# A change to a kernel

A Trainium2 kernel in Tile for eight cores. Each change is traced through the code before it is run; then its result is given, and at the end why.

## The inputs

From the reference program:

~~~python
kernel_name = 'mk_conv_preact_d2_conv_nchw192_1a3352'
~~~

The reference program's inputs, by name, type and shape, before any split over the cores:

~~~text
x: bfloat16 [32, 192, 56, 56]
L0_conv_W1: bfloat16 [256, 192]
L0_conv_b1: bfloat16 [256]
L0_conv_Wv: bfloat16 [256, 192]
L0_conv_bv: bfloat16 [256]
L0_conv_W2: bfloat16 [192, 256]
L0_conv_b2: bfloat16 [192]
L0_conv_alpha: bfloat16 [1]
L0_conv_beta: bfloat16 [1]
L1_conv_qkv_w: bfloat16 [576, 192]
L1_conv_qkv_b: bfloat16 [576]
L1_conv_proj_w: bfloat16 [192, 192]
L1_conv_proj_b: bfloat16 [192]
L1_conv_bias_table: bfloat16 [49, 6]
~~~

## The kernel

This version passes the check below. Parts that the changes do not touch are left out, as marked.

~~~python
import numpy as np
import concourse.bass as bass
import concourse.tile as tile
from concourse import mybir
from concourse.replica_groups import get_cc_xor_peer_info
F32 = mybir.dt.float32
BF = mybir.dt.bfloat16
AF = mybir.ActivationFunctionType
OP = mybir.AluOpType
AX = mybir.AxisListType
NI = 4
C = 192
HW = 56
PX = HW * HW
GROUPS = [list(range(8))]
def input_shard_spec():
    return {"x": (("core_a", "core_b", "hbm"), None, None, None)}
def yx(ap):
    return ap.rearrange("c (y x) -> c y x", x=HW)
class K:
    pass
def setup(k):
# ... lines 23 to 25 left out
    ident = cp.tile([128, 128], BF, name="ident")
# ... lines 27 to 29 left out
    G = cp.tile([96, 96], F32, name="G")
# ... lines 31 to 35 left out
    hm = cp.tile([128, 2, 4, 8, 4], BF, name="hm")
    nc.gpsimd.memset(hm[:], 0.0)
    hs = cp.tile([128, 2, 8], BF, name="hs")
    nc.gpsimd.memset(hs[:], 0.0)
    BO = cp.tile([128, 128], F32, name="BO")
# ... lines 41 to 48 left out
    ones = cp.tile([128, 32], BF, name="ones")
    nc.gpsimd.memset(ones[:], 1.0)
    k.ones = ones
    k.fill = k.wload.tile([128, 512], BF, name="fill")
    nc.vector.memset(k.fill[:], 0.0)
    k.ones128 = cp.tile([128, 1], BF, name="ones128")
    nc.gpsimd.memset(k.ones128[:], 1.0)
    left = cp.tile([112, 4], F32, name="left")
# ... lines 57 to 59 left out
    lr = cp.tile([112, 2], F32, name="lr")
    nc.vector.tensor_reduce(out=lr[:, 0:1], in_=left[:], axis=AX.X, op=OP.add)
    nc.vector.tensor_scalar(out=lr[:, 1:2], in0=lr[:, 0:1], scalar1=-1.0, scalar2=1.0, op0=OP.mult, op1=OP.add)
    PI = cp.tile([112, 7, 4], BF, name="PI")
# ... lines 64 to 68 left out
    k.PI = cp.tile([112, 7, 8, 4], BF, name="PIh")
    nc.gpsimd.tensor_copy(out=k.PI[:], in_=PI[:].unsqueeze(2).broadcast_to([112, 7, 8, 4]))
def setup_weights(k):
    nc, ins = k.nc, k.ins
    cp, ps, ident = k.const, k.ps0, k.ident
    def load_cast_col(name, dram_ap, shape):
        t = cp.tile(shape, BF, name=name + "_b")
        nc.sync.dma_start(out=t[:], in_=dram_ap)
        f = cp.tile(shape, F32, name=name)
        nc.vector.tensor_copy(out=f[:], in_=t[:])
        return f
    W1n = cp.tile([128, 2, 193], BF, name="W1n")
    nc.sync.dma_start(out=W1n[:, :, 0:192], in_=ins["L0_conv_W1"].rearrange("(t d) c -> d t c", t=2))
    with nc.allow_non_contiguous_dma(reason="bias columns"):
# ... lines 83 to 85 left out
        qb = cp.tile([128, 4], BF, name="qkb_b")
# ... lines 87 to 90 left out
        k.qkb = cp.tile([128, 4], F32, name="qkb")
        nc.vector.tensor_copy(out=k.qkb[:], in_=qb[:])
        k.pb = load_cast_col("pb", ins["L1_conv_proj_b"].rearrange("(t d) -> d t", t=2), [96, 2])
        ab = cp.tile([112, 2], BF, name="ab_b")
        nc.sync.dma_start(out=ab[:, 0:1], in_=ins["L0_conv_alpha"].unsqueeze(0).broadcast_to([112, 1]))
        nc.sync.dma_start(out=ab[:, 1:2], in_=ins["L0_conv_beta"].unsqueeze(0).broadcast_to([112, 1]))
        k.nab = cp.tile([112, 2], F32, name="nab")
# ... lines 98 to 100 left out
    def transposed(name, src, n_out, n_in, step, dst_p, dst_t, brow=None):
        nt = n_out // step
        nat = wl.tile([step, nt, n_in], BF, name=name + "_n")
        nc.sync.dma_start(out=nat[:], in_=src.rearrange("(t d) c -> d t c", t=nt))
        rows = dst_p + (1 if brow is not None else 0)
        T = cp.tile([rows, dst_t, n_out], BF, name=name)
        for ct in range(dst_t):
            for t0 in range(0, nt, 4):
                n = min(4, nt - t0)
                pt = ps.tile([dst_p, 4, step], BF, name="tp", tag="m")
# ... lines 111 to 113 left out
        if brow is not None:
            nc.sync.dma_start(out=T[dst_p:dst_p + 1, dst_t - 1, :], in_=brow.unsqueeze(0))
        return T
    k.W1T = transposed("W1T", ins["L0_conv_W1"], 256, 192, 128, 96, 2, ins["L0_conv_b1"])
    k.WvT = transposed("WvT", ins["L0_conv_Wv"], 256, 192, 128, 96, 2, ins["L0_conv_bv"])
    k.W2T = transposed("W2T", ins["L0_conv_W2"], 192, 256, 96, 128, 2)
    k.qkvT = transposed("qkvT", ins["L1_conv_qkv_w"], 576, 192, 96, 96, 2, ins["L1_conv_qkv_b"])
    k.wC = cp.tile([96, 2, 128], BF, name="wC")
    nc.vector.tensor_copy(out=k.wC[:, :, 0:64], in_=k.qkvT[0:96, :, 128:192])
    nc.vector.tensor_copy(out=k.wC[:, :, 64:128], in_=k.qkvT[0:96, :, 320:384])
    pn = wl.tile([96, 2, 192], BF, name="pw_n")
    nc.sync.dma_start(out=pn[:], in_=ins["L1_conv_proj_w"].rearrange("(t d) c -> d t c", t=2))
    k.pT = cp.tile([128, 2, 192], BF, name="pT")
    nc.vector.memset(k.pT[:], 0.0)
    for c, w in ((0, 128), (1, 64)):
        pt = ps.tile([128, 2, 96], BF, name="tp", tag="m")
# ... lines 130 to 132 left out
WIDE = 22
LV = 32
UROW = 14 * LV
CLS = [(4, 18), (1, 20), (1, 20), (0, 18)]
QX0 = [0, 11, 25, 38]
def setup_mask(k):
# ... lines 139 to 141 left out
    Te = k.Te = cp.tile([6, 49], F32, name="Te")
    nc.scalar.activation(out=Te[:], in_=Tn[:], func=AF.Exp)
    B = wl.tile([6, 7, 14, LV], BF, name="B")
    nc.gpsimd.memset(B[:], 0.0)
# ... lines 146 to 149 left out
    Z = wl.tile([6, UROW], BF, name="Z")
    nc.gpsimd.memset(Z[:], 0.0)
    n = 6 * 21 * UROW
    D = k.dram.tile([LV + n], BF, name="Dmask")
# ... lines 154 to 158 left out
    k.W = W = wl.tile([112, 14, 6, WIDE], BF, name="W")
# ... lines 160 to 164 left out
def split_mask(k):
    nc, cp, W = k.nc, k.const, k.W
    k.Mk = []
    for j in (0, 1, 3):
        e0, w = CLS[j]
        M = cp.tile([112, 6, 14, w], BF, name="Mk%d" % j)
        for h in range(6):
            if True:
                nc.gpsimd.tensor_copy(out=M[:, h], in_=W[:, :, h, e0:e0 + w])
        k.Mk.append(M)
    k.Mk = [k.Mk[0], k.Mk[1], k.Mk[1], k.Mk[2]]
def strip(s):
    return max(0, 8 * s - 3), min(HW, 8 * s + 5)
def krows(t):
    return max(0, 8 * t - 3), min(HW, 8 * t + 11)
def av_pieces(s):
    r0, r1 = strip(s)
    for t in (s - 1, s):
        if 0 <= t < 7:
            a, b = krows(t)
            a, b = max(a, r0), min(b, r1)
            for j in range(4):
                yield t, j, a, b
def setup_pad(k):
    nc = k.nc
    cp = k.const
    k.padr = {s: cp.tile([128, 2, strip(s)[1] - strip(s)[0], HW], BF, name="padr%d" % s) for s in (0, 7)}
    k.pade = cp.tile([128, 2, 2, 3], BF, name="pade")
    tot = cp.tile([128, 2], F32, name="padtot")
    ones = cp.tile([112, 32], BF, name="ones_late")
    nc.vector.memset(ones[:], 1.0)
    nc.vector.tensor_tensor(out=ones[0:96, 0:1], in0=k.mv, in1=k.mv, op=OP.is_equal)
    for ct in range(2):
        heads = [(32 * h, h) for h in range(4)] if ct == 0 else [(64, 4), (96, 5)]
# ... lines 199 to 203 left out
        for s in (3, 0, 7):
            r0, r1 = strip(s)
            den = k.psd.tile([128, r1 - r0, HW], F32, name="dpad", tag="d")
            for g, h in heads:
                first = True
                for t, j, a, b in av_pieces(s):
                    w = CLS[j][1]
                    q = QX0[j]
                    o = 8 * t - 3
                    nc.tensor.matmul(den[g:g + 32, a - r0:b - r0, q:q + w], lhsT=ones[:],
                                     rhs=k.Mk[j][:, h, a - o:b - o, :], start=first, stop=True, skip_group_check=True)
                    first = False
            if s == 3:
                nc.scalar.copy(out=tot[lo:, ct:ct + 1], in_=den[lo:, 4, 28:29])
            if s in (0, 7):
                nc.scalar.activation(out=k.padr[s][lo:, ct], in_=den[lo:], func=AF.Identity, scale=-1.0, bias=tot[lo:, ct:ct + 1])
            else:
                for e in range(2):
                    nc.scalar.activation(out=k.pade[lo:, ct, e, :], in_=den[lo:, 4, 53 * e:53 * e + 3], func=AF.Identity, scale=-1.0, bias=tot[lo:, ct:ct + 1])
def group_norm(k, x, xn, order):
    nc, sm = k.nc, k.small
    st = sm.tile([96, 2, 7, 6], F32, name="gst")
    mv = sm.tile([96, 2, 2], F32, name="gmv")
    for ct in range(2):
        for q in range(7):
            nc.vector.bn_stats(out=st[:, ct, q, :], in_=x[:, ct, 448 * q:448 * q + 448])
            yield
        nc.vector.bn_aggr(out=mv[:, ct, :], in_=st[:, ct])
        if ct == 0:
            k.mv = mv[:, 0, 0:1]
    me = sm.tile([96, 2, 2], F32, name="gme")
# ... lines 235 to 238 left out
    pg = k.b([96, 2, 2], F32, "pg")
    nc.tensor.matmul(pg[:].rearrange("p a b -> p (a b)"), lhsT=k.G[:], rhs=me[:].rearrange("p a b -> p (a b)"), start=True, stop=True)
    k.me = me[:, 0, 0:1]
    yield
    ge = sm.tile([96, 2, 2], F32, name="gge")
    nc.vector.tensor_copy(out=ge[:], in_=pg[:])
    va = sm.tile([96, 2], F32, name="gva")
# ... lines 246 to 249 left out
    rs = sm.tile([96, 2], F32, name="grs")
    nc.scalar.activation(out=rs[:], in_=va[:], func=AF.Ln)
    nc.scalar.activation(out=rs[:], in_=rs[:], func=AF.Exp, scale=-0.5)
    yield
    nb = sm.tile([96, 2], F32, name="gnb")
# ... lines 255 to 258 left out
    for ct in range(2):
        for dst, src in order(xn[0:96, ct, :], x[:, ct, :]):
            if k.starting and n % 2 == 0:
                nc.vector.tensor_scalar(out=dst, in0=src, scalar1=rs[:, ct:ct + 1], scalar2=nb[:, ct:ct + 1], op0=OP.mult, op1=OP.add)
            elif k.starting and n % 4 == 1:
                nc.scalar.activation(out=dst, in_=src, func=AF.Identity, scale=rs[:, ct:ct + 1], bias=nb[:, ct:ct + 1])
            else:
                nc.gpsimd.tensor_scalar(out=dst, in0=src, scalar1=rs[:, ct:ct + 1], scalar2=nb[:, ct:ct + 1], op0=OP.mult, op1=OP.add)
            n += 1
            yield
    k.st = st
def warm_up(k, after, n, cols=512):
    p, w = after.shape
    k.nc.vector.tensor_copy(out=k.fill[0:p, 0:w], in_=after)
    o = k.b([128, 512], F32, "warm")
    for _ in range(n):
        k.nc.tensor.matmul(o[:, 0:cols], lhsT=k.ident[:], rhs=k.fill[:, 0:cols], start=True, stop=True)
def region_order(xn, x):
    v = xn.rearrange("c (j r y x) -> c j r y x", r=4, y=4, x=28)
    for r in range(4):
        ry, rx = r // 2, r % 2
        yield v[:, :, r], yx(x)[:, 28 * ry:28 * ry + 28, 28 * rx:28 * rx + 28].rearrange("c (j y) x -> c j y x", y=4)
def block_order(xn, x):
    v = xn.rearrange("c (t j y x) -> c t j y x", j=4, y=8, x=14)
    for j in range(4):
        yield v[:, :, j], x.rearrange("c (t y x) -> c t y x", y=8, x=HW)[:, :, :, 14 * j:14 * j + 14]
def load(k, i):
    x = k.xp.tile([96, 2, PX], BF, name="x")
    src = k.ins["x"][i].rearrange("(t c) h w -> c t (h w)", t=2)
    for ct in range(2):
        k.nc.sync.dma_start(out=x[:, ct, :], in_=src[:, ct, :])
    return x
def split_hi_lo(k, src, hi, lo):
    k.nc.vector.tensor_copy(out=hi, in_=src)
    k.nc.vector.tensor_sub(out=lo, in0=src, in1=hi)
def together(*gens):
    gens = list(gens)
    while gens:
        for g in list(gens):
            if next(g, gens) is gens:
                gens.remove(g)
            else:
                yield
def layer0(k, i, x, xn):
    nc, sm = k.nc, k.small
    yield from group_norm(k, x, xn, region_order)
    def chunk(ct, r, j):
        p = 97 if ct else 96
        return xn[0:p, ct, 448 * j + 112 * r:448 * j + 112 * r + 112]
    k.phase = ""
    xT = k.xT
# ... lines 310 to 320 left out
    def gather_T(lhs, alloc):
        o = alloc([128, 193], F32, "gT")
        for r in range(4):
            for j in range(7):
                nc.tensor.matmul(o[32 * r:32 * r + 32, :], lhsT=lhs(j, r), rhs=xT[:, j, r, 0:193], start=(j == 0), stop=(j == 6))
        return o
    def back(src, dst, alloc):
        o = alloc([97, 2, 128], BF, "bk")
        nc.tensor.transpose(o[0:96, 0, :], src[:, 0:96], k.ident[:])
        nc.tensor.transpose(o[0:97, 1, :], src[:, 96:193], k.ident[:])
        yield
        nc.vector.tensor_copy(out=dst[0:96, 0, :], in_=o[0:96, 0, :])
        nc.vector.tensor_copy(out=dst[0:97, 1, :], in_=o[0:97, 1, :])
        yield
    C2 = sm.tile([97, 2, 4, 2, 32], BF, name="C2")
    poolf = sm.tile([128, 193], F32, name="poolf")
    rn = sm.tile([112, 7, 4, 8], F32, name="rn")
    def proj_d(W, rhs, n, name, alloc):
        o = alloc([128, 2, n], F32, name)
        for dt in range(2):
            for ct in range(2):
                w = 97 if ct else 96
                nc.tensor.matmul(o[:, dt, :], lhsT=W[0:w, ct, 128 * dt:128 * dt + 128], rhs=rhs[0:w, ct, :], start=(ct == 0), stop=(ct == 1))
        return o
    def norms():
        for j in range(7):
            sq = k.sqp.tile([128, 2, 448], BF, name="sq")
            for dt in range(2):
                o = k.b([128, 448], F32, "xq")
                if k.starting and dt == 0 and j < 3:
                    nc.tensor.matmul(o[:], lhsT=k.ident[:], rhs=k.fill[:, 0:448], start=True, stop=True)
                for ct in range(2):
                    nc.tensor.matmul(o[:], lhsT=k.W1T[0:96, ct, 128 * dt:128 * dt + 128], rhs=xn[0:96, ct, 448 * j:448 * j + 448], start=(ct == 0), stop=(ct == 1))
                yield
                nc.scalar.activation(out=sq[:, dt, :], in_=o[:], func=AF.Square, bias=k.b1[:, dt:dt + 1])
                yield
            ssq = k.b([112, 4, 8], F32, "ssq")
# ... lines 358 to 362 left out
    def centers():
        pp = gather_T(lambda j, r: k.PI[:, j].rearrange("p h m -> p (h m)"), k.c)
        yield
        nc.vector.tensor_scalar(out=poolf[:], in0=pp[:], scalar1=1.0 / 196, scalar2=None, op0=OP.mult)
        poolb = sm.tile([128, 193], BF, name="poolb", tag="tb")
        nc.vector.tensor_copy(out=poolb[:], in_=poolf[:])
        yield
        poolh = sm.tile([97, 2, 128], BF, name="poolh", tag="th")
        yield from back(poolb, poolh, k.c)
        pool = poolh[:].rearrange("p t (r h m) -> p t r h m", r=4, h=8)[:, :, :, 0, :]
        cq = proj_d(k.W1T, pool, 16, "cq", k.c)
        yield
        cqs = sm.tile([128, 2, 16], F32, name="cqs")
        nc.vector.tensor_copy(out=cqs[:], in_=cq[:])
        csq = sm.tile([128, 2, 16], F32, name="csq")
        nc.vector.tensor_mul(out=csq[:], in0=cqs[:], in1=cqs[:])
        yield
        cnp = k.c([128, 32], F32, "cnp")
        nc.tensor.matmul(cnp[:], lhsT=k.BO[:], rhs=csq[:].rearrange("p a b -> p (a b)"), start=True, stop=True)
        yield
        cr = sm.tile([128, 32], F32, name="cr")
        nc.vector.tensor_scalar(out=cr[:], in0=cnp[:], scalar1=1e-24, scalar2=None, op0=OP.max)
        yield
        nc.scalar.activation(out=cr[:], in_=cr[:], func=AF.Ln, scale=65536.0)
        nc.scalar.activation(out=cr[:], in_=cr[:], func=AF.Exp, scale=-0.5, bias=k.l256[:])
        yield
        cn = sm.tile([128, 2, 16], F32, name="cn")
        nc.vector.tensor_mul(out=cn[:].rearrange("p a b -> p (a b)"), in0=cqs[:].rearrange("p a b -> p (a b)"), in1=cr[:])
        cb = sm.tile([128, 2, 4, 8, 4], F32, name="cb")
# ... lines 392 to 395 left out
        ch = sm.tile([128, 2, 128], BF, name="ch", tag="c1")
        cl = sm.tile([128, 2, 128], BF, name="cl")
# ... lines 398 to 415 left out
    rn = rn[:].rearrange("p j r h -> p (j r h)")
    nc.scalar.activation(out=rn, in_=rn, func=AF.Ln, scale=65536.0)
    nc.scalar.activation(out=rn, in_=rn, func=AF.Exp, scale=-0.5, bias=k.l256[0:112])
    yield
    k.phase = ""
    sg = k.simp.tile([112, 224, 4], F32, name="sg")
    mx = sm.tile([112, 224], F32, name="mx")
    eqt = k.simp.tile([128, 896], BF, name="eqt", tag="e")
    mk = k.simp.tile([112, 224, 4], BF, name="mk")
    acc = sm.tile([112, 224], BF, name="acc")
    sim = k.simp.tile([112, 7, 4, 32], BF, name="sim")
    def assign(a, b):
        s = sg[:, a:b, :]
        sf = s.rearrange("p a m -> p (a m)")
        nc.scalar.activation(out=sf, in_=sf, func=AF.Exp, scale=k.nab[:, 0:1], bias=k.nab[:, 1:2])
        yield
        nc.vector.tensor_scalar(out=sf, in0=sf, scalar1=1e19, scalar2=1.0, op0=OP.min, op1=OP.add)
        yield
        nc.scalar.activation(out=sf, in_=sf, func=AF.Ln)
        nc.scalar.activation(out=sf, in_=sf, func=AF.Exp, scale=-1.0)
        yield
        nc.vector.tensor_reduce(out=mx[:, a:b], in_=s, axis=AX.X, op=OP.max)
# ... lines 438 to 451 left out
    for j0, j1 in ((0, 2), (2, 4), (4, 6), (6, 7)):
        S = k.b([112, j1 - j0, 4, 2, 32], F32, "S0")
# ... lines 454 to 474 left out
    yield
    pa = gather_T(lambda j, r: sim[:, j, r, :], k.b)
    yield
    agb = sm.tile([128, 193], BF, name="agb", tag="tb")
    nc.vector.tensor_add(out=agb[:], in0=pa[:], in1=poolf[:])
    yield
    ag = sm.tile([97, 2, 128], BF, name="ag", tag="th")
    yield from back(agb, ag, k.b)
    pn = k.b([128, 1], F32, "pn")
    for j in range(7):
        nc.tensor.matmul(pn[:], lhsT=mkv[:, j, :], rhs=k.ones[0:112, 0:1], start=(j == 0), stop=(j == 6))
    yield
    rc = sm.tile([128, 1], F32, name="rc")
# ... lines 488 to 492 left out
    avm = sm.tile([128, 2, 128], BF, name="avm", tag="c1")
# ... lines 494 to 504 left out
    simt = k.simp.tile([128, 896], BF, name="simt", tag="e")
# ... lines 506 to 516 left out
    for ct in range(2):
        for ry, j0, j1, rx in ((a, b, c, d) for a in range(2) for b, c in ((0, 4), (4, 7)) for d in range(2)):
# ... lines 519 to 523 left out
            o = k.b([96, n, 28], F32, "o0")
            nc.tensor.matmul(o[:].rearrange("p a b -> p (a b)"), lhsT=k.Zr[:, r, 96 * ct:96 * ct + 96], rhs=simT[:, j0:j1].rearrange("p a b -> p (a b)"), start=True, stop=not act)
            if act:
                nc.tensor.matmul(o[:], lhsT=k.ident[0:96, 0:96], rhs=xv, start=False, stop=True)
            yield
            if act:
                nc.scalar.activation(out=xv, in_=o[:], func=AF.Identity, bias=k.b2[:, ct:ct + 1])
            else:
                nc.vector.scalar_tensor_tensor(out=xv, in0=o[:], scalar=k.b2[:, ct:ct + 1], in1=xv, op0=OP.add, op1=OP.add)
            yield
def background(k):
    for i in range(NI):
        xn = k.xn[(2 * i) % 3]
        k.phase = "dve"
# ... lines 538 to 540 left out
        for _ in group_norm(k, k.xs[i], xn, block_order):
            if saves:
                ct, q = saves.pop(0)
                dst = k.X1[:, ct, 64 * i + 8 * q:64 * i + 8 * q + 8, :].rearrange("p y x -> p (y x)")
                k.nc.sync.dma_start(out=dst, in_=k.xs[i][:, ct, 448 * q:448 * q + 448])
# ... lines 546 to 549 left out
def on_act(k):
    k.turn += {"act": 0.1, "dve": 0.9, "dve2": 0.9, "mid": 0.5, "": 0.5}[k.phase]
    if k.turn >= 1:
        k.turn -= 1
        return True
    return False
def qkv_uses(k, i, qk=(), v=()):
    nc = k.nc
    xn = k.xn[(2 * i + 1) % 3]
    def use(w, t, evs, raster=False):
        box = []
        def mm():
            o = k.f([128, 448], F32, "qkp")
            box.append(o)
            for ct in range(2):
                rhs = xn[0:96, ct, 448 * t:448 * t + 448]
                d = o[:]
                if raster:
                    rhs = rhs.rearrange("c (j y x) -> c y j x", j=4, x=14)
                    d = d.rearrange("c (y j x) -> c y j x", j=4, x=14)
                nc.tensor.matmul(d, lhsT=w(ct), rhs=rhs, start=(ct == 0), stop=(ct == 1))
        def ev():
            for e in evs:
                e(box[0])
        return mm, ev
    def act_bias(dst, p, c, shape=None):
        def e(o):
            src = o[p] if shape is None else shape(o[p])
            if on_act(k):
                nc.scalar.activation(out=dst, in_=src, func=AF.Identity, bias=k.qkb[p, c:c + 1])
            else:
                nc.vector.tensor_scalar(out=dst, in0=src, scalar1=k.qkb[p, c:c + 1], scalar2=None, op0=OP.add)
        return e
    vec_bias = act_bias
    full, lo, hi = slice(0, 128), slice(0, 64), slice(64, 128)
    def spread(kt, kz, heads, c):
        def e(o):
            for h in heads:
                g = 32 * (h % 4)
                s = g + (64 if c else 0)
                nc.sync.dma_start(out=kz[g:g + 32, h, :], in_=kt[s:s + 32, c, :])
        return e
    def q_c(t):
        dst = k.qC[lo, 448 * t:448 * t + 448].rearrange("c (y j x) -> c y j x", j=4, x=14)
        return act_bias(dst, lo, 2, lambda o: o.rearrange("c (j y x) -> c y j x", j=4, x=14))
    for t in qk:
        kt = k.kp.tile([128, 2, 448], BF, name="kt")
        kz = k.kz[k.nkz % 3]
        k.nkz += 1
        k.kt[i, t] = kz
        yield use(lambda ct: k.qkvT[0:96, ct, 192:320], t, [vec_bias(kt[:, 0, :], full, 1), spread(kt, kz, range(4), 0)])
        yield use(lambda ct: k.wC[:, ct, :], t, [q_c(t), vec_bias(kt[hi, 1, :], hi, 2), spread(kt, kz, (4, 5), 1)])
        yield use(lambda ct: k.qkvT[0:96, ct, 0:128], t, [act_bias(k.qA[:, 448 * t:448 * t + 448], full, 0)], True)
    for t in v:
        V = k.Vp.tile([112, 4, 192], BF, name="V")
        k.V[i, t] = V
        for j0 in (0, 2):
            box = []
            def mm(j0=j0, box=box):
                o = k.f([112, 2, 192], F32, "vp")
                box.append(o)
                for jj in range(2):
                    j = j0 + jj
                    for ct in range(2):
                        w = 97 if ct else 96
                        kb = xn[0:w, ct, 448 * t + 112 * j:448 * t + 112 * j + 112]
                        nc.tensor.matmul(o[:, jj, :], lhsT=kb, rhs=k.qkvT[0:w, ct, 384:576], start=(ct == 0), stop=(ct == 1))
            def ev(j0=j0, box=box, V=V):
                if not on_act(k):
                    nc.vector.tensor_copy(out=V[:, j0:j0 + 2, :], in_=box[0][:])
                else:
                    nc.scalar.copy(out=V[:, j0:j0 + 2, :], in_=box[0][:])
            yield mm, ev
SCALE = 32 ** -0.5
def av_steps(k, i, s, fq):
    nc = k.nc
    r0, r1 = strip(s)
    R = r1 - r0
    n = R * HW
    x = k.xs[i]
    st = {}
    pieces = list(av_pieces(s))
    flat = lambda t: t.rearrange("p a b -> p (a b)")
    def pads(dst, ct):
        if s in (0, 7):
            nc.tensor.matmul(flat(dst[:]), lhsT=k.ident[:], rhs=flat(k.padr[s][:, ct]), start=True, stop=True, skip_group_check=True)
        else:
            for e in range(2):
                nc.tensor.matmul(dst[:, :, 53 * e:53 * e + 3], lhsT=k.ident[:], rhs=k.pade[:, ct, e, :].unsqueeze(1).broadcast_to([128, R, 3]), start=(e == 0), stop=True, skip_group_check=True)
    def piece(m, half):
        t, j, a, b = pieces[m]
        k.mask(i, t, j)
        w = CLS[j][1]
        q0 = QX0[j]
        base = krows(t)[0]
        P = k.P[i, t, j]
        V = k.V[i, t]
        heads = range(4) if half == 0 else (4, 5)
        for h in heads:
            g = 32 * (h if half == 0 else h - 4)
            rhs = P[:, h, (a - base) * w:(b - base) * w]
            nc.tensor.matmul(st["num"][g:g + 32, a - r0:b - r0, q0:q0 + w], lhsT=V[:, j, 32 * h:32 * h + 32], rhs=rhs,
                             start=(m == 0 and half == 0), stop=True, skip_group_check=True)
        for h in heads:
            g = 32 * (h if half == 0 else h - 2)
            rhs = P[:, h, (a - base) * w:(b - base) * w]
            nc.tensor.matmul(st["den"][g:g + 32, a - r0:b - r0, q0:q0 + w], lhsT=k.ones[0:112, :], rhs=rhs, start=False, stop=True, skip_group_check=True)
    def begin_a():
        st["den"] = k.nd([128, R, HW], "den")
        st["num"] = k.nd([128, R, HW], "num")
        st["at"] = k.at[k.nat % 2]
        k.nat += 1
        pads(st["den"], 0)
    def begin_b():
        st["den"] = st["num"] = k.nd([128, R, HW], "numden")
        pads(st["den"], 1)
    def rcp_a():
        rd = st["rd"] = k.rdp.tile([128, 448], F32, name="rd")
        nc.scalar.activation(out=rd[:, 0:n], in_=flat(st["den"][:]), func=AF.Ln)
        nc.scalar.activation(out=rd[:, 0:n], in_=rd[:, 0:n], func=AF.Exp, scale=-1.0, accum_out=k.es[:, 336 + 8 * i + s:337 + 8 * i + s])
    def rcp_b():
        rd = st["rd"] = k.rdp.tile([128, 448], F32, name="rd")
        nc.scalar.activation(out=rd[0:64, 0:n], in_=flat(st["den"][64:128]), func=AF.Ln)
        nc.scalar.activation(out=rd[0:64, 0:n], in_=rd[0:64, 0:n], func=AF.Exp, scale=-1.0, accum_out=k.es[0:64, 368 + 8 * i + s:369 + 8 * i + s])
    def mul(half):
        p = slice(0, 64 if half else 128)
        nc.vector.tensor_mul(out=st["at"][p, half, 0:n], in0=flat(st["num"][p]), in1=st["rd"][p, 0:n])
    def proj(co):
        box = []
        def mm():
            o = k.f([96, 448], F32, "pr")
            box.append(o)
            for ct in range(2):
                nc.tensor.matmul(o[:, 0:n], lhsT=k.pT[:, ct, 96 * co:96 * co + 96], rhs=st["at"][:, ct, 0:n], start=(ct == 0), stop=(ct == 1))
        def ev():
            xv = x[:, co, r0 * HW:r1 * HW]
            nc.vector.scalar_tensor_tensor(out=xv, in0=box[0][:, 0:n], scalar=k.pb[:, co:co + 1], in1=xv, op0=OP.add, op1=OP.add)
            if co == 1:
                k.strip_done(i, s)
        return mm, ev
    def finish():
        mul(1)
        fq.append(proj(0))
        fq.append(proj(1))
    def burst(half, m0):
        def e():
            if m0 == 0:
                (begin_b if half else begin_a)()
            for m in range(m0, min(m0 + 4, len(pieces))):
                piece(m, half)
        return e
    A = [burst(0, m) for m in range(0, len(pieces), 4)]
    B = [burst(1, m) for m in range(0, len(pieces), 4)]
    return [None] + A + [None, rcp_a, lambda: mul(0)] + B + [None, rcp_b, finish]
def attention(k):
    nc = k.nc
    slots = [(i, t, j, hp) for i in range(NI) for t in range(7) for j in range(4) for hp in range(3)]
    N = len(slots)
    fq, av = [], []
    pend = []
    later = []
    masked = set()
    S = {}
    k.P, k.V, k.kt = {}, {}, {}
    k.nat = 0
    def fstep():
        if pend:
            pend.pop()()
        if fq:
            mm, ev = fq.pop(0)
            mm()
            pend.append(ev)
    def fflush():
        while pend or fq:
            fstep()
    def emit_s(n):
# ... lines 726 to 729 left out
        if hp == 0:
            k.P[i, t, j] = k.Pp.tile([112, 6, 14 * w], BF, name="P", tag="P%d" % w)
        S[n] = k.ps_s.tile([112, 2, 512], F32, name="S")
        q = (k.qA if hp < 2 else k.qC)[:]
        for hh in range(2):
            kb = k.kt[i, t][:, 2 * hp + hh, 112 * j:112 * j + 112]
            qb = yx(q)[:, a:b, QX0[j]:QX0[j] + w]
            nc.tensor.matmul(S[n][:, hh, 0:m], lhsT=kb, rhs=qb, start=True, stop=True)
    def emit_exp(n):
        i, t, j, hp = slots[n]
        a, b = krows(t)
        m = (b - a) * CLS[j][1]
        nc.scalar.activation(out=k.P[i, t, j][:, 2 * hp:2 * hp + 2, 0:m], in_=S.pop(n)[:, :, 0:m], func=AF.Exp, scale=SCALE, accum_out=k.es[0:112, n:n + 1])
    def mask(i, t, j):
        if (i, t, j) in masked:
            return
        masked.add((i, t, j))
        a, b = krows(t)
        o = a - (8 * t - 3)
        P = k.P[i, t, j]
        m = (b - a) * CLS[j][1]
        mk = k.Mk[j][:, :, o:o + b - a, :].rearrange("p h b e -> p h (b e)")
        eng = nc.gpsimd if i < NI - 1 and j in (1, 2) and (j == 1 or t not in (0, 6)) else nc.vector
        eng.tensor_tensor(out=P[:, :, 0:m], in0=P[:, :, 0:m], in1=mk, op=OP.mult)
    k.mask = mask
    def strip_done(i, s):
        cuts = k.cuts(i)
        if s in cuts:
            c = cuts.index(s)
            r0 = strip(cuts[c - 1])[1] if c else 0
            later.append([8 if i < NI - 1 else 6 if s in (4, 5) else 2, lambda: send(k, i, r0, strip(s)[1], later)])
    k.strip_done = strip_done
    fq += qkv_uses(k, 0, (0, 1), (0,))
    fflush()
    hold = k.small.tile([96, 1], F32, name="ghold")
    nc.gpsimd.tensor_tensor(out=hold[:], in0=k.st[:, 1, 6, 0:1], in1=k.qA[0:96, 0:1], op=OP.mult)
    steps_done = 0
    emit_s(0)
    for n in range(N):
        i, t, j, hp = slots[n]
        pos = n % 12
        if pos == 0:
            av += av_steps(k, i, t - 1, fq) if t else (av_steps(k, i - 1, 6, fq) + av_steps(k, i - 1, 7, fq) if i else [])
            total = len(av)
            gone = 0
            if t < 6:
                fq += qkv_uses(k, i, (t + 2,) if t < 5 else (), (t + 1,))
            elif i + 1 < NI:
                while k.ready < i + 2:
                    next(k.bg)
                fq += qkv_uses(k, i + 1, (0, 1), (0,))
        if pos == 11:
            while len(fq) > 2 or (pend and fq):
                fstep()
        if n + 1 < N:
            if pos == 11 and (slots[n + 1][0], slots[n + 1][1]) not in k.kt:
                fflush()
            emit_s(n + 1)
        emit_exp(n)
        if hp == 1 and n > 2:
            pi, pt, pj, _ = slots[n - 2]
            mask(pi, pt, pj)
        fstep()
        want = total * (pos + 1) // 12
        while gone < want:
            one = av.pop(0)
            gone += 1
            if one:
                one()
        if len(fq) > 10 - pos:
            fstep()
        goal = NB * ((n + 1) / 66 if n < 66 else 1 + (n - 65) / 84)
        while steps_done < goal:
            steps_done += 1
            if next(k.bg, "end") == "end":
                steps_done = 1e9
        run_later(later, 1)
    for s in (6, 7):
        for one in av_steps(k, NI - 1, s, fq):
            if one:
                one()
        fflush()
    while later:
        run_later(later, 1)
NB = 188
LEAD = 50
def run_later(later, n):
    for one in list(later):
        one[0] -= n
        if one[0] <= 0:
            later.remove(one)
            one[1]()
def pieces_of_image(k, i):
    r0 = 0
    for s in k.cuts(i):
        yield i, r0, strip(s)[1]
        r0 = strip(s)[1]
def send(k, i, r0, r1, later):
    nc = k.nc
    every, sem = k.every[i, r0]
    if i == NI - 1 and r0 >= strip(4)[0]:
        if r0 >= strip(6)[0]:
            k.final.append((i, r0, r1))
        else:
            send_to_first(k, [(i, r0, r1)])
            later.append([4, lambda: store_pieces(k, [(i, r0, r1)])])
        return
    inc = k.cc.remote_dma_broadcast_einops(every[:], k.xs[i][:, :, r0 * HW:r1 * HW], remote_sem=sem, repeat="R p t f -> S R t p f")
    k.cc.wait_inc(sem, inc, acquire=[every[:]])
    def store():
        out = k.out.rearrange("(r i) c h w -> i r c (h w)", i=NI)[i]
        nc.sync.dma_start(out=out[:, :, r0 * HW:r1 * HW], in_=every[:].rearrange("r t p f -> r (t p) f"), cond=k.first)
    later.append([10 if i < NI - 1 else 3, store])
    if r1 == HW and i + 3 < NI:
        later.append([24, lambda: k.xs.append(load(k, i + 3))])
def send_to_first(k, pcs):
    nc, cc = k.nc, k.cc
    for arm in k.tc.SwitchCoreId([mybir.EngineType.Pool], n=128):
# ... lines 848 to 850 left out
        for i, r0, r1 in pcs:
            every, sem = k.every[i, r0]
            for ct in range(2):
                cc.remote_dma(every[rank, ct], k.xs[i][:, ct, r0 * HW:r1 * HW], remote_sem=sem, pid=to.peer_pid,
                              routing_id=to.peer_routing_id, dma_engine_mask=to.peer_dma_mask)
        if rank == 0:
# ... lines 857 to 860 left out
def store_pieces(k, pcs):
    nc = k.nc
    for i, r0, r1 in pcs:
        every, sem = k.every[i, r0]
        out = k.out.rearrange("(r i) c h w -> i r c (h w)", i=NI)[i]
        nc.sync.dma_start(out=out[:, :, r0 * HW:r1 * HW], in_=every[:].rearrange("r t p f -> r (t p) f"), cond=k.first)
LIMIT = 2.0 ** 50
def check_range(k):
# ... lines 869 to 875 left out
    n = k.small.tile([128, 1], F32, name="okn")
    nc.vector.tensor_reduce(out=n[:], in_=k.oks[:], axis=AX.X, op=OP.add)
    nb = k.small.tile([128, 2], BF, name="okb")
    nc.vector.tensor_copy(out=nb[:, 0:1], in_=n[:])
    nc.vector.tensor_copy(out=nb[:, 1:2], in_=n[:])
    o = k.f([1, 2], F32, "okp")
    nc.tensor.matmul(o[:], lhsT=k.ones128[:], rhs=nb[:], start=True, stop=True)
    c = k.small.tile([1, 1], mybir.dt.int32, name="okc")
    nc.vector.tensor_copy(out=c[:], in_=o[0:1, 0:1])
    return nc.values_load(c[0:1, 0:1], min_val=0, max_val=1024)
def raster_order(xn, x):
    yield xn, x
def guarded(k):
    from contextlib import ExitStack
    nc, tc, ins = k.nc, k.tc, k.ins
    PS = bass.MemoryType.PSUM
    with ExitStack() as es:
        pool = lambda name, bufs, **kw: es.enter_context(tc.tile_pool(name=name, bufs=bufs, **kw))
        cp = pool("g_const", 1)
        tmp = tc.tile_pool(name="g_tmp", bufs=1)
        tp = tmp.__enter__()
        pp = pool("g_ps", 1, space=PS)
        k.b = lambda shape, dt, name: pp.tile(shape, dt, name=name, tag="gn")
        WW = 62
        XP = k.dram.tile([97, 2, 64 * NI + 8, WW], BF, name="g_xp")
        Y = k.dram.tile([96, 2, 64 * NI, HW], BF, name="g_y")
        T = tp.tile([6, 49], BF, name="g_T")
        nc.sync.dma_start(out=T[:], in_=ins["L1_conv_bias_table"].rearrange("i h -> h i"))
        B = tp.tile([6, 21, 14, LV], BF, name="g_B")
# ... lines 905 to 910 left out
        D = k.dram.tile([LV + n], BF, name="g_D")
        nc.sync.dma_start(out=D[0:LV].unsqueeze(0), in_=B[0:1, 0, 0, :])
        nc.sync.dma_start(out=D[LV:LV + n].rearrange("(u h f) -> h u f", h=6, u=21), in_=B[:].rearrange("h u c v -> h u (c v)"))
        M = cp.tile([112, 14, 6, 20], BF, name="g_M")
# ... lines 915 to 918 left out
        z = tp.tile([97, 34 * WW], BF, name="g_z")
        nc.vector.memset(z[:], 0.0)
        rows = 64 * NI + 8
        for ct in range(2):
            for r in range(0, rows, 33):
                m = min(33, rows - r)
                nc.sync.dma_start(out=XP[:, ct, r:r + m, :].rearrange("p y x -> p (y x)"), in_=z[:, 0:m * WW])
        for i in range(NI):
            for ct in range(2):
                nc.sync.dma_start(out=k.X1[:, ct, 64 * i + HW:64 * i + 64, :].rearrange("p y x -> p (y x)"), in_=z[0:96, 0:8 * HW])
        tmp.__exit__(None, None, None)
        fp = pool("g_work", 1)
        x = k.xp.tile([96, 2, PX], BF, name="x")
        xn = k.xn[0]
        for i in range(NI):
            nc.sync.dma_start(out=x[:], in_=k.X1[:, :, 64 * i:64 * i + HW, :].rearrange("p t y x -> p t (y x)"))
            for _ in group_norm(k, x, xn, raster_order):
                pass
            for ct in range(2):
                w = 97 if ct else 96
                nc.sync.dma_start(out=XP[0:w, ct, 64 * i + 3:64 * i + 3 + HW, 3:3 + HW], in_=yx(xn[0:w, ct, :]))
        with tc.For_i(0, 8 * 8 * NI, 8) as r:
            for j in range(4):
                xw = fp.tile([97, 2, 14, 20], BF, name="g_xw")
                x1 = fp.tile([96, 2, 8, 14], BF, name="g_x1")
                xq = fp.tile([97, 2, 8, 14], BF, name="g_xq")
# ... lines 945 to 949 left out
                q = fp.tile([96, 2, 112], BF, name="g_q")
                kk = fp.tile([96, 2, 280], BF, name="g_k")
                for dst, src, c0, m in ((q, xq, 0, 112), (kk, xw, 192, 280)):
                    o = pp.tile([96, 2, 512], F32, name="g_qk", tag="qk")
# ... lines 954 to 958 left out
                V = fp.tile([100, 3, 192], BF, name="g_V")
                for c in range(3):
                    n = 100 if c < 2 else 80
                    o = pp.tile([100, 192], F32, name="g_v", tag="gn")
# ... lines 963 to 966 left out
                at = fp.tile([128, 2, 112], BF, name="g_at")
                nc.vector.memset(at[64:128, 1], 0.0)
                for h in range(6):
                    g, p = h // 3, 32 * (h % 3)
                    S = pp.tile([112, 14, 20], F32, name="g_S", tag="S")
                    nc.tensor.matmul(S[:].rearrange("p a b -> p (a b)"), lhsT=q[p:p + 32, g, :], rhs=kk[p:p + 32, g, :], start=True, stop=True)
                    l = fp.tile([112, 14, 20], F32, name="g_l")
                    nc.vector.scalar_tensor_tensor(out=l[:], in0=S[:], scalar=SCALE, in1=M[:, :, h, :], op0=OP.mult, op1=OP.add)
                    lf = l[:].rearrange("p a b -> p (a b)")
                    mx = fp.tile([112, 1], F32, name="g_mx")
# ... lines 977 to 979 left out
                    e = fp.tile([112, 280], F32, name="g_e")
                    den = fp.tile([112, 1], F32, name="g_den")
                    nc.scalar.activation(out=e[:], in_=lf, func=AF.Exp, accum_out=den[:])
                    nc.vector.reciprocal(out=den[:], in_=den[:])
                    P = fp.tile([112, 280], BF, name="g_P")
                    nc.vector.tensor_scalar(out=P[:], in0=e[:], scalar1=den[:, 0:1], scalar2=None, op0=OP.mult)
                    pt = pp.tile([100, 3, 112], BF, name="g_pt", tag="pt")
                    PT = fp.tile([100, 3, 112], BF, name="g_PT")
# ... lines 988 to 992 left out
                    O = pp.tile([32, 112], F32, name="g_O", tag="O")
                    for c in range(3):
                        n = 100 if c < 2 else 80
                        nc.tensor.matmul(O[:], lhsT=V[0:n, c, 32 * h:32 * h + 32], rhs=PT[0:n, c, :], start=(c == 0), stop=(c == 2))
                    nc.scalar.copy(out=at[p:p + 32, g, :], in_=O[:])
                y = fp.tile([96, 2, 8, 14], BF, name="g_yb")
                for co in range(2):
                    o = pp.tile([96, 8, 14], F32, name="g_pr", tag="gn")
                    for ct in range(2):
                        nc.tensor.matmul(o[:].rearrange("p a b -> p (a b)"), lhsT=k.pT[:, ct, 96 * co:96 * co + 96], rhs=at[:, ct, :], start=(ct == 0), stop=(ct == 1))
                    nc.vector.scalar_tensor_tensor(out=y[:, co], in0=o[:], scalar=k.pb[:, co:co + 1], in1=x1[:, co], op0=OP.add, op1=OP.add)
                    nc.sync.dma_start(out=Y[:, co, bass.ds(r, 8), 14 * j:14 * j + 14], in_=y[:, co])
        ev = [k.dram.tile([8, 2, 96, PX], BF, name="g_ev%d" % i) for i in range(NI)]
        with tc.collective(replica_groups=GROUPS, shared_outs=[t[:] for t in ev], sems=NI) as cc:
            for i in range(NI):
                inc = cc.remote_dma_broadcast_einops(ev[i][:], Y[:, :, 64 * i:64 * i + HW, :].rearrange("p t y x -> p t (y x)"), remote_sem=cc.sems[i], repeat="R p t f -> S R t p f")
                cc.wait_inc(cc.sems[i], inc, acquire=[ev[i][:]])
        out = k.out.rearrange("(r i) c h w -> i r c (h w)", i=NI)
        for i in range(NI):
            nc.sync.dma_start(out=out[i], in_=ev[i][:].rearrange("r t p f -> r (t p) f"), cond=k.first)
def kernel(tc: tile.TileContext, ins: dict, outs: list) -> None:
    from contextlib import ExitStack
    k = K()
    k.tc, k.nc, k.ins, k.out = tc, tc.nc, {n: v[tuple(slice(None) for _ in v.shape)] for n, v in ins.items()}, outs[0]
    nc = k.nc
    PS = bass.MemoryType.PSUM
    k.cuts = lambda i: [1, 2, 3, 4, 5, 7] if i < NI - 1 else [1, 2, 3, 4, 5, 6, 7]
    k.first = nc.sync.partition_id() == 0
    with ExitStack() as es:
        es.enter_context(nc.allow_low_precision(reason="bf16 operands, float32 sums"))
        es.enter_context(nc.allow_non_contiguous_dma(reason="image rows"))
        pool = lambda name, bufs, **kw: es.enter_context(tc.tile_pool(name=name, bufs=bufs, **kw))
        nc.scalar.preload_act_table_set("natural_log_exp_and_others")
        k.dram = pool("dram", 1, space=bass.MemoryType.DRAM)
        k.const = pool("const", 1)
        k.X1 = k.dram.tile([96, 2, 64 * NI, HW], BF, name="X1")
        k.xp = pool("xp", 3)
        k.small = pool("small", 1)
        k.starting = True
        k.turn, k.phase = 0.0, ""
        work = pool("work", 1)
        k.simp = pool("simp", 1)
        k.sqp = pool("sqp", 2)
        with tc.tile_pool(name="ps0", bufs=6, space=PS) as ps0, tc.tile_pool(name="psd", bufs=2, space=PS) as psd, tc.tile_pool(name="wload", bufs=1) as wl:
            k.ps0, k.psd, k.wload = ps0, psd, wl
            k.b = k.f = lambda shape, dt, name: ps0.tile(shape, dt, name=name, tag="m")
            k.c = lambda shape, dt, name: psd.tile(shape, dt, name=name, tag="d")
            k.xn = [work.tile([97, 2, PX], BF, name="xn%d" % v) for v in range(3)]
            k.Tn = wl.tile([6, 49], BF, name="Tn")
            nc.sync.dma_start(out=k.Tn[:], in_=k.ins["L1_conv_bias_table"].rearrange("i h -> h i"))
            k.xs = [load(k, 0)]
# ... lines 1044 to 1051 left out
            row = wl.tile([1, 448], BF, name="row")
# ... lines 1053 to 1057 left out
            k.l256 = k.const.tile([128, 1], F32, name="l256")
            nc.vector.memset(k.l256[:], float(np.log(256.0)))
            k.xT = work.tile([112, 7, 4, 194], BF, name="xT")
            nc.gpsimd.memset(k.xT[:, :, :, 192:194], 1.0)
            k.Zr = work.tile([128, 4, 192], BF, name="Zr")
# ... lines 1063 to 1070 left out
                next(k.bg)
            warm_up(k, k.me, 8)
            while k.ready < 1:
                next(k.bg)
            k.ok = work.tile([128, 1], F32, name="ok")
            k.oks = work.tile([128, 8], F32, name="oks")
            k.es = work.tile([128, 402], BF, name="es")
            nc.vector.memset(k.es[:], 0.0)
            k.at = [work.tile([128, 2, 448], BF, name="at%d" % v) for v in range(2)]
            for v in range(2):
                nc.gpsimd.memset(k.at[v][:, 1, :], 0.0)
            k.qA = work.tile([128, PX], BF, name="qA")
            k.qC = work.tile([128, PX], BF, name="qC")
            nc.vector.memset(k.qC[64:128, :], 0.0)
            k.kz = [work.tile([128, 6, 448], BF, name="kz%d" % v) for v in range(3)]
            k.nkz = 0
            for v in range(3):
                nc.gpsimd.memset(k.kz[v][:], 0.0)
        k.starting = False
        inner = es.enter_context(ExitStack())
        pool = lambda name, bufs, **kw: inner.enter_context(tc.tile_pool(name=name, bufs=bufs, **kw))
        k.Pp = pool("Pp", 6)
        k.kp = pool("kp", 1)
        k.Vp = pool("Vp", 4)
        k.rdp = pool("rdp", 1)
        k.ps_s = pool("ps_s", 2, space=PS)
        k.ps_m = pool("ps_m", 4, space=PS)
        k.nd = lambda shape, name: k.ps_m.tile(shape, F32, name=name, tag="m")
        k.b = k.c = k.f = lambda shape, dt, name: k.ps_m.tile(shape, dt, name=name, tag="m")
        pcs = [p for i in range(NI) for p in pieces_of_image(k, i)]
        k.every = {}
        for i, r0, r1 in pcs:
            k.every[i, r0] = k.dram.tile([8, 2, 96, (r1 - r0) * HW], BF, name="every%d_%d" % (i, r0))
        with tc.collective(replica_groups=GROUPS, shared_outs=[t[:] for t in k.every.values()] + [k.oks[:]], sems=len(pcs) + 1) as k.cc:
            for key, sem in zip(k.every, k.cc.sems):
                k.every[key] = (k.every[key], sem)
            k.final = []
            attention(k)
            send_to_first(k, k.final)
            store_pieces(k, k.final)
            safe = check_range(k)
        inner.close()
        with tc.If(safe < 1024):
            guarded(k)
~~~

## The check

Each version is built for the chip and then run in the instruction-level simulator with its race detector on. The run must end, and the outputs must be finite and agree with the reference within bounds. A version can fail by a data race, a semaphore race, a deadlock, NaN or inf, wrong values, a read of memory that it has not written, or a refusal by the build. The simulator fills memory that was never written with NaN and refuses most reads of bytes that still belong to an earlier tile. Tile gives a tile its slot at its first write; tiles of one tag take their slots in the order in which the code first writes them, while other ready work may be reordered; a deadlock over slots is found when the kernel is built.

## Change 1, to the kernel above

~~~diff
--- before.py
+++ after.py
@@ -648,32 +648,32 @@
         for h in heads:
             g = 32 * (h if half == 0 else h - 4)
             rhs = P[:, h, (a - base) * w:(b - base) * w]
-            nc.tensor.matmul(st["num"][g:g + 32, a - r0:b - r0, q0:q0 + w], lhsT=V[:, j, 32 * h:32 * h + 32], rhs=rhs,
+            nc.tensor.matmul(st["num", half][g:g + 32, a - r0:b - r0, q0:q0 + w], lhsT=V[:, j, 32 * h:32 * h + 32], rhs=rhs,
                              start=(m == 0 and half == 0), stop=True, skip_group_check=True)
         for h in heads:
             g = 32 * (h if half == 0 else h - 2)
             rhs = P[:, h, (a - base) * w:(b - base) * w]
-            nc.tensor.matmul(st["den"][g:g + 32, a - r0:b - r0, q0:q0 + w], lhsT=k.ones[0:112, :], rhs=rhs, start=False, stop=True, skip_group_check=True)
+            nc.tensor.matmul(st["den", half][g:g + 32, a - r0:b - r0, q0:q0 + w], lhsT=k.ones[0:112, :], rhs=rhs, start=False, stop=True, skip_group_check=True)
     def begin_a():
-        st["den"] = k.nd([128, R, HW], "den")
-        st["num"] = k.nd([128, R, HW], "num")
+        st["den", 0] = k.nd([128, R, HW], "den")
+        st["num", 0] = k.nd([128, R, HW], "num")
         st["at"] = k.at[k.nat % 2]
         k.nat += 1
-        pads(st["den"], 0)
+        pads(st["den", 0], 0)
     def begin_b():
-        st["den"] = st["num"] = k.nd([128, R, HW], "numden")
-        pads(st["den"], 1)
+        st["den", 1] = st["num", 1] = k.nd([128, R, HW], "numden")
+        pads(st["den", 1], 1)
     def rcp_a():
-        rd = st["rd"] = k.rdp.tile([128, 448], F32, name="rd")
-        nc.scalar.activation(out=rd[:, 0:n], in_=flat(st["den"][:]), func=AF.Ln)
+        rd = st["rd", 0] = k.rd()
+        nc.scalar.activation(out=rd[:, 0:n], in_=flat(st["den", 0][:]), func=AF.Ln)
         nc.scalar.activation(out=rd[:, 0:n], in_=rd[:, 0:n], func=AF.Exp, scale=-1.0, accum_out=k.es[:, 336 + 8 * i + s:337 + 8 * i + s])
     def rcp_b():
-        rd = st["rd"] = k.rdp.tile([128, 448], F32, name="rd")
-        nc.scalar.activation(out=rd[0:64, 0:n], in_=flat(st["den"][64:128]), func=AF.Ln)
+        rd = st["rd", 1] = k.rd()
+        nc.scalar.activation(out=rd[0:64, 0:n], in_=flat(st["den", 1][64:128]), func=AF.Ln)
         nc.scalar.activation(out=rd[0:64, 0:n], in_=rd[0:64, 0:n], func=AF.Exp, scale=-1.0, accum_out=k.es[0:64, 368 + 8 * i + s:369 + 8 * i + s])
     def mul(half):
         p = slice(0, 64 if half else 128)
-        nc.vector.tensor_mul(out=st["at"][p, half, 0:n], in0=flat(st["num"][p]), in1=st["rd"][p, 0:n])
+        nc.vector.tensor_mul(out=st["at"][p, half, 0:n], in0=flat(st["num", half][p]), in1=st["rd", half][p, 0:n])
     def proj(co):
         box = []
         def mm():
@@ -804,11 +804,30 @@
             if next(k.bg, "end") == "end":
                 steps_done = 1e9
         run_later(later, 1)
-    for s in (6, 7):
-        for one in av_steps(k, NI - 1, s, fq):
-            if one:
-                one()
-        fflush()
+    wide = [k.kz[v][:].rearrange("p h n -> p (h n)").bitcast(F32)[:, 448 * u:448 * u + 448] for v in range(2) for u in range(2)]
+    k.rd = lambda: wide.pop(0)
+    nd = k.nd
+    six, seven = ([one for one in av_steps(k, NI - 1, s, fq) if one] for s in (6, 7))
+    banks = []
+    def short(shape, name):
+        if name != "num":
+            banks.append(k.ps_s.tile([128, 2, 512], F32, name="S"))
+        return banks[-1][:, 1 if name == "num" else 0, 0:shape[1] * HW].rearrange("p (a b) -> p a b", b=HW)
+    def split(steps):
+        h = (len(steps) - 4) // 2
+        return steps[:h], steps[h], steps[h + 1], steps[h + 2:-2], steps[-2], steps[-1]
+    a6, rcp_a6, mul6, b6, rcp_b6, fin6 = split(six)
+    a7, rcp_a7, mul7, b7, rcp_b7, fin7 = split(seven)
+    for one in a6:
+        one()
+    fflush()
+    for one in b6 + [rcp_a6, rcp_b6]:
+        one()
+    k.nd = short
+    for one in a7 + b7 + [rcp_a7, rcp_b7, mul6, fin6, mul7, fin7]:
+        one()
+    k.nd = nd
+    fflush()
     while later:
         run_later(later, 1)
 NB = 188
@@ -1016,7 +1035,7 @@
     k.tc, k.nc, k.ins, k.out = tc, tc.nc, {n: v[tuple(slice(None) for _ in v.shape)] for n, v in ins.items()}, outs[0]
     nc = k.nc
     PS = bass.MemoryType.PSUM
-    k.cuts = lambda i: [1, 2, 3, 4, 5, 7] if i < NI - 1 else [1, 2, 3, 4, 5, 6, 7]
+    k.cuts = lambda i: [1, 2, 3, 4, 5, 7] if i < NI - 1 else [1, 2, 3, 4, 5, 7]
     k.first = nc.sync.partition_id() == 0
     with ExitStack() as es:
         es.enter_context(nc.allow_low_precision(reason="bf16 operands, float32 sums"))
@@ -1092,7 +1111,8 @@
         k.Pp = pool("Pp", 6)
         k.kp = pool("kp", 1)
         k.Vp = pool("Vp", 4)
-        k.rdp = pool("rdp", 1)
+        rdp = pool("rdp", 1)
+        k.rd = lambda: rdp.tile([128, 448], F32, name="rd")
         k.ps_s = pool("ps_s", 2, space=PS)
         k.ps_m = pool("ps_m", 4, space=PS)
         k.nd = lambda shape, name: k.ps_m.tile(shape, F32, name=name, tag="m")
~~~

### Trace

1. Hunks in order.
 - `piece`, `begin_a/b`, `rcp_a/b` and `mul`: the keys of `st` become `("den", half)`, `("num", half)` and `("rd", half)`, and `rd` comes from `k.rd()`. They touch `ps_m` tag "m" and the `rdp` slot.
 - The tail of `attention`: `wide` gives four fp32 views in `k.kz[0]` and `k.kz[1]`. Strips 6 and 7 of image 3 are interleaved, strip 7 takes PSUM from `ps_s` through `short`, and `k.nd` is swapped and restored.
 - `k.cuts` for image 3 loses cut 6, which changes the keys and sizes of `every` and the count of `sems`.
 - The pools: `k.rdp` becomes a local `rdp` plus the lambda `k.rd`.

2. Renamed keys. Does any reader still use an old key? `piece(m, half)` reads `st["num", half]` and `st["den", half]`. `begin_a` sets key 0 of each and `begin_b` sets key 1. `rcp_a` reads den 0 and `rcp_b` reads den 1. `mul(half)` reads num and rd under `half`, and `finish` calls `mul(1)`. `pads` takes `dst` as an argument. `st["at"]` keeps its name. Every printed use agrees. The new keys also keep num 0 reachable after `begin_b`, which the delayed `mul6` needs.

3. `split`. `strip(6)` is (45, 53). `av_pieces(6)` gives t=5 and t=6 with four j each, so 8 pieces and two bursts per half. The filtered list is A,A,rcp_a,mul,B,B,rcp_b,finish, length 8, so h = 2, `steps[2]` is `rcp_a`, `steps[3]` is the mul, `steps[4:-2]` is B,B, and the last two are `rcp_b` and `finish`. `strip(7)` is (53, 56). Only t=6 qualifies, giving 4 pieces, one burst per half and length 6. Then h = 1, and the slices are A, rcp_a, mul, B, rcp_b, finish. Both are right.

4. `wide`. A `kz` tile is [128, 6, 448] bf16, so 2688 elements flat and 1344 as fp32. The views are 0:448 and 448:896, inside the row and 4-byte aligned. Four views meet four calls: `rcp_a6`, `rcp_b6`, `rcp_a7`, `rcp_b7`. The list does not run dry, and no later call of `k.rd` is printed.
 Who still reads these bytes? `k.nkz` counts 28 tiles. The last, (3, 6), is index 27 and uses `kz[0]`; index 25 uses `kz[1]`. The last S matmul on `kz[0]` is issued at n = N-1 by `emit_s`, before the tail. `rcp_a6` writes `kz[0]` afterwards, and Tile orders that write after the matmul reads through the access history of the same tile. No later code needs the zeros in `kz`. Whether `bitcast` keeps the tile identity and halves the last dimension is not printed; nothing shown contradicts it.

5. Are the bytes that `mul` reads written? `rcp_a` writes `rd[:, 0:n]`, with n = 448 for strip 6 and 168 for strip 7, over all 128 partitions. `mul(0)` reads exactly those. `rcp_b` writes `rd[0:64, 0:n]`, and `mul(1)` reads `slice(0, 64)`. The in-place Exp follows the Ln on the same view, so that dependence is tracked. `mul` has one PSUM input and one SBUF input, which VectorE may take.

6. PSUM of strip 6. `a6` takes den6 and num6 in `ps_m`, which has four one-bank slots. Is a bank available if a `pr` result is pending? The `ev` of that result comes only in `fflush`, so it may hold one slot. The strip 5 tiles have all had their readers issued by pos 11, since `want = total`. Three slots can therefore be freed, and two are needed. `fflush` then allocates any remaining strip 5 `pr` tiles, each with its `ev` issued in that flush. `numden` for `b6` follows when one of those is evacuated. That leaves den6, num6 and numden6 held. den6 is released by `rcp_a6`. No cycle appears.

7. PSUM of strip 7. With `k.nd = short`, `begin_a` asks for "den": a new S tile, `[:, 0, 0:168]`. "num" takes `banks[-1][:, 1, 0:168]`. `begin_b` asks for "numden": a second S tile, index 0. One S tile is 2×512 fp32, two banks, so den7 and num7 sit in different banks. `ps_s` has two slots, and exactly two S tiles are made in the tail. The previous holders are S[N-1] and S[N-2], whose `emit_exp` calls are already issued. The tile has 128 partitions instead of 112, but the bytes per partition are equal. The name "S" matches that in `emit_s`. If the default tag ignored the name, four extra banks would be wanted beside 4 + 4; an explicit `name="S"` in both places points to one tag.

8. Accumulation flags. The Trainium skill's PSUM page says that `first_mm` clears bits over the whole 2 KiB bank in the written quadrants. For den7, `pads` writes all 168 columns on 128 partitions with `start=True`, then the ones matmuls add. For num7, m=0 half 0 starts each of quadrants 0 to 3 once. Its clear covers only bank 1 of the slot, not den7 in bank 0. Do the four pieces cover every read column? The ranges are 0:18, 11:31, 25:45 and 38:56, rows 53:56 each, so all 168 columns are written. First writes overwrite and the overlaps add. numden7 starts with `pads(..., 1)` over 128 partitions, then adds. Old score bits cannot survive in the read columns.

9. Views. `short` returns an AP, while `nd` returned a tile. `dst[:]`, `st["den", 1][64:128]` and `st["num", half][p]` slice only the leading dimension of it. Partial indexing of APs already occurs, as in `k.out.rearrange(...)[i]`. `flat` merges 3×56 contiguous elements. These are legal.

10. Bank conflicts. PE writes strip 7 in `ps_s` while ScalarE reads den6 and numden6 in `ps_m`, which are other banks. `rcp_a7` reads bank 0 of the first S tile, and `mul7` reads bank 1. Where ScalarE and VectorE both read numden (partitions 64:128 and 0:64), `mul(1)` needs the result of `rcp_b`. Ordered.

11. `at` buffers. Strip 5 and strip 7 share one and strip 6 has the other. Could `mul7` overwrite strip 5's data before its projections? The `fflush` after `a6` issues both strip 5 projection matmuls, and `mul7` is issued later as a tracked write after read. The projections of strips 6 and 7 run in the last `fflush`, from two distinct buffers. Partitions 64:128 of half 1 stay zero from the setup memset.

12. `P` and `V` lifetimes. The tail allocates neither. Each P tag has six slots, and t=5 and t=6 need four. V needs two of four. `k.mask` runs before each piece's matmuls and marks (3, 6, 3) once.

13. Cuts. `pieces_of_image` for image 3 now ends with (3, 45, 56). `strip_done(3, 7)` finds index 5 and `r0 = strip(5)[1]` = 45, so the key matches. `strip_done(3, 6)` does nothing. In `send`, 45 ≥ `strip(6)[0]` = 45, so the piece goes to `k.final`. The earlier cuts 4 and 5 give r0 = 29 and 37, on the other branch as before. `every` has 11·56 = 616 columns, and the count of `sems` follows `len(pcs) + 1`. Is rows 45:56 complete when sent? Both strips' residual updates are issued in the last `fflush`, before the `later` loop runs and before `send_to_first(k, k.final)`. The strip 5 send waits 6 ticks and still runs in that loop. Lines 848 to 850 and 857 to 860 of `send_to_first` are left out.

14. `check_range` is partly left out. The accumulator columns for strips 6 and 7 of image 3 are 366, 367, 398 and 399, unchanged and all below 402, and they are issued before the check. `k.rdp` has no remaining printed use.

15. Weighing. No fault was reached. The riskiest new access is the fp32 write into `k.kz[0]`, closed by the last `emit_s` being issued before the tail on the same tracked tile. Next is the pair den7/num7 in one S slot, closed by the 512-column split into two banks. The remaining risk is in the bitcast and the tag default. The forecast is a pass.

Verdict before the run: it passes the check (chance of passing: 86 in 100).

### Result

The version passed the check.

## Why change 1 passed

A near version produced NaN or inf:

~~~text
concourse.bass_interp.WorkerFailure: Worker process crashed during simulation: 1 (exit code 1), 3 (exit code 1), 4 (exit code 1), 5 (exit code 1), 6 (exit code 1), 8 (exit code 1)
Worker 1 raised bass_rust.NonfiniteError: dt.float32@numden_9169_set:[[448, 128], [1, 448]]_acted has 12789 nan elements, 22.30224609375%
(The other workers' errors are in this exception's `raised`, and on stderr.)
~~~

From that version to this one:

~~~diff
--- before.py
+++ after.py
@@ -649,30 +649,30 @@
             g = 32 * (h if half == 0 else h - 4)
             rhs = P[:, h, (a - base) * w:(b - base) * w]
-            nc.tensor.matmul(st["num"][g:g + 32, a - r0:b - r0, q0:q0 + w], lhsT=V[:, j, 32 * h:32 * h + 32], rhs=rhs,
+            nc.tensor.matmul(st["num", half][g:g + 32, a - r0:b - r0, q0:q0 + w], lhsT=V[:, j, 32 * h:32 * h + 32], rhs=rhs,
                              start=(m == 0 and half == 0), stop=True, skip_group_check=True)
         for h in heads:
             g = 32 * (h if half == 0 else h - 2)
             rhs = P[:, h, (a - base) * w:(b - base) * w]
-            nc.tensor.matmul(st["den"][g:g + 32, a - r0:b - r0, q0:q0 + w], lhsT=k.ones[0:112, :], rhs=rhs, start=False, stop=True, skip_group_check=True)
+            nc.tensor.matmul(st["den", half][g:g + 32, a - r0:b - r0, q0:q0 + w], lhsT=k.ones[0:112, :], rhs=rhs, start=False, stop=True, skip_group_check=True)
     def begin_a():
-        st["den"] = k.nd([128, R, HW], "den")
-        st["num"] = k.nd([128, R, HW], "num")
+        st["den", 0] = k.nd([128, R, HW], "den")
+        st["num", 0] = k.nd([128, R, HW], "num")
         st["at"] = k.at[k.nat % 2]
         k.nat += 1
-        pads(st["den"], 0)
+        pads(st["den", 0], 0)
     def begin_b():
-        st["den"] = st["num"] = k.nd([128, R, HW], "numden")
-        pads(st["den"], 1)
+        st["den", 1] = st["num", 1] = k.nd([128, R, HW], "numden")
+        pads(st["den", 1], 1)
     def rcp_a():
         rd = st["rd", 0] = k.rd()
-        nc.scalar.activation(out=rd[:, 0:n], in_=flat(st["den"][:]), func=AF.Ln)
+        nc.scalar.activation(out=rd[:, 0:n], in_=flat(st["den", 0][:]), func=AF.Ln)
         nc.scalar.activation(out=rd[:, 0:n], in_=rd[:, 0:n], func=AF.Exp, scale=-1.0, accum_out=k.es[:, 336 + 8 * i + s:337 + 8 * i + s])
     def rcp_b():
         rd = st["rd", 1] = k.rd()
-        nc.scalar.activation(out=rd[0:64, 0:n], in_=flat(st["den"][64:128]), func=AF.Ln)
+        nc.scalar.activation(out=rd[0:64, 0:n], in_=flat(st["den", 1][64:128]), func=AF.Ln)
         nc.scalar.activation(out=rd[0:64, 0:n], in_=rd[0:64, 0:n], func=AF.Exp, scale=-1.0, accum_out=k.es[0:64, 368 + 8 * i + s:369 + 8 * i + s])
     def mul(half):
         p = slice(0, 64 if half else 128)
-        nc.vector.tensor_mul(out=st["at"][p, half, 0:n], in0=flat(st["num"][p]), in1=st["rd", half][p, 0:n])
+        nc.vector.tensor_mul(out=st["at"][p, half, 0:n], in0=flat(st["num", half][p]), in1=st["rd", half][p, 0:n])
     def proj(co):
         box = []
~~~

The tail runs `b6` before `rcp_a6`: `for one in b6 + [rcp_a6, rcp_b6]`. Its first burst calls `begin_b`, which in the near version executed `st["den"] = st["num"] = k.nd([128, R, HW], "numden")`. The closures look `st` up when called, so the later `rcp_a6` took `flat(st["den"][:])` from numden, all 128 partitions by 448 columns. That is the `[[448, 128], [1, 448]]` of the message, with "numden" in its name; `rcp_b` would cover only 64 partitions. Partitions 0:64 of numden hold the numerators of heads 4 and 5, which can be negative, and Ln of a negative number is NaN. 128·448 = 57344 and 12789/57344 = 22.3%, which fits somewhat under half of the 28672 numerator elements. The message does not give the partitions, so negative numerators are the likely reading.

The passing version writes `st["den", 1] = st["num", 1]` and reads `st["den", 0]` in `rcp_a`, so `begin_b` replaces nothing. `st["num", half]` protects `mul6` too, which runs after `b6`. In the kernel before the change one key sufficed, because the list put `rcp_a` and `mul(0)` ahead of B. The rule comes from the code: a dictionary entry read late gives its last value.

On a chip. No chip run of this version is shown, and a pass in the simulator leaves that open.

The trace in hindsight. The forecast was right. Step 2 decided it by pairing every key, but gave the late read only for num ("keep num 0 reachable after `begin_b`, which the delayed `mul6` needs"). `rcp_a6` also runs after `begin_b`, and that den read is where the near version failed. Step 15 ranked `k.kz[0]` riskiest instead.
Step 11 is false: "The `fflush` after `a6` issues both strip 5 projection matmuls". At pos 11 `finish` leaves two entries in `fq`; 2 > 10 - 11, so `fstep` issues `proj(0)` in the slot loop and only `proj(1)` remains. Both still precede `mul7`.
Steps 4 and 7 rested on guesses about `bitcast` and the default tag; the pass settles that both built and ran in the simulator. Step 13 left out lines of `send_to_first`.

To carry over. When steps that share a mutable dictionary are reordered, list for each delayed closure which assignment was last made to every key it reads, denominators as well as numerators.
